# A change to a kernel

A Trainium2 kernel in Tile for eight cores. Each change is traced through the code before it is run; then its result is given, and at the end why.

## The inputs

From the reference program:

~~~python
kernel_name = 'mk_conv_preact_d2_conv_nchw64_d5a6e7'
~~~

The reference program's inputs, by name, type and shape, before any split over the cores:

~~~text
x: bfloat16 [8, 64, 256, 256]
L0_conv_w_LL: bfloat16 [64, 64]
L0_conv_b_LL: bfloat16 [64]
L0_conv_w_LH: bfloat16 [64, 64]
L0_conv_b_LH: bfloat16 [64]
L0_conv_w_HL: bfloat16 [64, 64]
L0_conv_b_HL: bfloat16 [64]
L0_conv_w_HH: bfloat16 [64, 64]
L0_conv_b_HH: bfloat16 [64]
L1_conv_weights1: bfloat16 [64, 64, 32, 32]
L1_conv_weights2: bfloat16 [64, 64, 32, 32]
~~~

## The kernel

This version passes the check below.

~~~python
import math
import ml_dtypes
import numpy as np
from concourse import bass, mybir
from concourse.libnrt import ArmIdentity
from concourse.kernels.custom_comms.operand import get_peer_info
_CORES = ("core_a", "core_b", "hbm")
_RANK_ARM = {a.logical: a for a in (ArmIdentity(k, n=128) for k in range(128))}
BF = mybir.dt.bfloat16
F32 = mybir.dt.float32
ALU = mybir.AluOpType
ACT = mybir.ActivationFunctionType
NB = 8
XR = 6
def input_shard_spec():
    return {
        "x": (None, None, _CORES, None),
        "L1_conv_weights1": (None, None, None, _CORES),
        "L1_conv_weights2": (None, None, None, _CORES),
    }
def _tables():
    n = np.arange(256)
    end = (n == 0) | (n == 255)
    eps_n = np.where(end, 1.0, 2.0)
    low = np.arange(32)
    kk = np.concatenate([low, 224 + low])
    eps_k = np.where((kk == 0) | (kk == 255), 1.0, 2.0)
    cos_l = np.cos(np.pi * n[:, None] * low[None, :] / 255.0)
    cos_k = np.cos(np.pi * n[:, None] * kk[None, :] / 255.0)
    dwf = eps_n[:, None] * cos_l
    dw = np.stack([dwf, dwf[n ^ 1]], 1).reshape(2, 128, 64).transpose(1, 0, 2)
    dh = (eps_n[:, None] * cos_k).reshape(128, 2, 64)
    ck = (cos_k * eps_k[None, :]).T.reshape(2, 2, 16, 128, 2).transpose(1, 0, 2, 4, 3)
    cl = (cos_l * np.where(low == 0, 1.0, 2.0)[None, :]).T
    bf = ml_dtypes.bfloat16
    sgn = np.array([1.0, -1.0])
    mix = np.zeros((2, 64, 2, 2, 2, 64), np.float32)
    bc = np.zeros((4, 2, 2), np.float32)
    for s2 in range(2):
        for a in range(2):
            for eh in range(2):
                for ew in range(2):
                    mix[s2, :, a, eh, ew, :] = 0.25 * sgn[s2 * eh] * sgn[a * ew] * np.eye(64)
                    bc[2 * a + s2, eh, ew] = 0.5 * sgn[s2 * eh] * sgn[a * ew]
    w1 = np.zeros((128, 774), np.float32)
    w1[:, 0:512] = mix.reshape(128, 512)
    w1[:, 512:640] = np.eye(128)
    w1[:4, 640:644] = bc.reshape(4, 4)
    w2 = np.zeros((128, 640), np.float32)
    w1[:, 646:774] = dw.reshape(128, 128)
    w2[:, 0:128] = dh.reshape(128, 128)
    w2[:64, 128:384] = ck.reshape(64, 256)
    w2[:32, 384:640] = cl
    f = np.zeros((128, 260), np.float32)
    p = np.arange(128)
    f[:, 0:128] = ((p[:, None] % 64) // 2 == (p[None, :] % 64) // 2)
    for q in range(128):
        if q % 32 < 16:
            f[q, 128 + q % 2] = 1.0 / 32.0
            f[q, 130 + q % 2] = 1.0 / (32.0 * 4096.0)
    same = (p[:, None] % 64) == (p[None, :] % 64)
    f[:, 132:260] = 255.0 * 255.0 * same * np.where((p[:, None] >= 64) & (p[None, :] >= 64), -1.0, 1.0)
    dc = np.zeros((8, 128, 2), np.float32)
    dc[0, :, 1] = 1.0
    dc[0, :64, 0] = 510.0 * 510.0
    return w1.astype(bf), w2.astype(bf), f, dc
def kernel(tc, ins, outs):
    nc = tc.nc
    out = outs[0]
    x = ins["x"]
    pid = nc.partition_id()
    t_w1, t_w2, t_f, t_dc = _tables()
    d_w1 = nc.inline_tensor(t_w1, name="tab_w1")
    d_w2 = nc.inline_tensor(t_w2, name="tab_w2")
    d_f = nc.inline_tensor(t_f, name="tab_f")
    d_dc = nc.inline_tensor(t_dc, name="tab_dc")
    with (
        tc.tile_pool(name="cst", bufs=1) as cst,
        tc.tile_pool(name="wk", bufs=2) as wk,
        tc.tile_pool(name="one", bufs=1) as one,
        tc.tile_pool(name="pb", bufs=2, space=bass.MemoryType.PSUM) as pb,
        tc.tile_pool(name="ps", bufs=2, space=bass.MemoryType.PSUM) as ps,
    ):
        w1t = cst.tile([128, 774], BF, name="w1t")
        w2t = cst.tile([128, 640], BF, name="w2t")
        fc = cst.tile([128, 260], F32, name="fc")
        dcm = cst.tile([128, 2], F32, name="dcm")
        wl1 = cst.tile([128, 64, 128], BF, name="wl1")
        wm = cst.tile([128, 2, 128], F32, name="wm")
        wsum = cst.tile([128, 128], F32, name="wsum")
        bconst = cst.tile([128, 2], F32, name="bconst")
        wn = cst.tile([128, 2, 64], BF, name="wn")
        eps_t = cst.tile([128, 1], F32, name="eps_t")
        b4 = cst.tile([4, 64], BF, name="b4")
        csrc = cst.tile([1, 64], BF, name="csrc")
        cdst = cst.tile([8, NB, 64], BF, name="cdst")
        xb = [cst.tile([128, 16, 256], BF, name=f"xb{i}") for i in range(XR)]
        slots_d = cst.tile([128, 3, 4096], BF, name="slots_d")
        slots_x = [cst.tile([128, 4, 4096], BF, name=f"slots_x{i}") for i in range(2)]
        sg = [cst.tile([16, 4, 128], F32, name=f"sg{i}") for i in range(2)]
        yr = [cst.tile([128, 4, 2, 64], BF, name=f"yr{i}") for i in range(4)]
        gall = [cst.tile([128, 16, 2, 64], BF, name=f"gall{i}") for i in range(3)]
        tz = [cst.tile([128, 64, 2, 2], BF, name=f"tz{i}") for i in range(2)]
        acc = [cst.tile([128, 2, 8], F32, name=f"acc{i}") for i in range(2)]
        mix = w1t[:, 0:512].rearrange("p (a e f) -> p a e f", a=2, e=2)
        idb = w1t[:, 512:640]
        bcf = w1t[0:4, 640:644].rearrange("p (h d) -> p h d", h=2)
        dw = w1t[:, 646:774].rearrange("p (c l) -> p c l", c=2)
        dh = w2t[:, 0:128].rearrange("p (d k) -> p d k", d=2)
        ck = w2t[0:64, 128:384].rearrange("p (d u) -> p d u", d=2)
        cl = w2t[:, 384:640]
        gm = fc[:, 0:128]
        wmode = wl1
        def load_x(b, n=1):
            t = xb[b % XR]
            s = 16 // n
            for j in range(n):
                for d in range(2):
                    nc.sync.dma_start(
                        out=t[64 * d : 64 * d + 64, s * j : s * j + s],
                        in_=x[b].rearrange("c (u d) w -> d c u w", d=2)[d][:, s * j : s * j + s],
                    )
        nc.gpsimd.memset(eps_t[:], 1e-5)
        warm = cst.tile([128, 1], F32, name="warm")
        nc.scalar.activation(out=warm[:], in_=eps_t[:], func=ACT.Sqrt)
        load_x(0, 2)
        for s, nm in enumerate("LL LH HL HH".split()):
            nc.gpsimd.dma_start(out=wn[64 * (s % 2) : 64 * (s % 2) + 64, s // 2], in_=ins["L0_conv_w_" + nm][:, :])
            nc.gpsimd.dma_start(out=b4[s : s + 1, :], in_=ins["L0_conv_b_" + nm][:].rearrange("(p o) -> p o", p=1))
        nc.gpsimd.dma_start(out=dcm[:], in_=d_dc[bass.ds(pid, 1), :, :].rearrange("r p o -> p (r o)"))
        nc.sync.dma_start(out=fc[:], in_=d_f[:, :])
        nc.sync.dma_start(out=w1t[:], in_=d_w1[:, :])
        load_x(1, 2)
        nc.sync.dma_start(out=w2t[:], in_=d_w2[:, :])
        def behind(ap):
            nc.sync.keepalive_nop([nc.sync.lower_ap(ap)])
        raw = [xb[XR - 2], xb[XR - 1]]
        prev = w2t[:]
        for o in range(2):
            for h, nm in enumerate(("L1_conv_weights1", "L1_conv_weights2")):
                behind(prev)
                prev = raw[o][64 * h : 64 * h + 64]
                nc.sync.dma_start(out=prev, in_=ins[nm][:, 32 * o : 32 * o + 32].rearrange("i o k l -> i o (k l)"))
        for b in range(2, XR - 2):
            for d in range(2):
                behind(prev)
                prev = xb[b][64 * d : 64 * d + 64]
                nc.sync.dma_start(out=prev, in_=x[b].rearrange("c (u d) w -> d c u w", d=2)[d])
        for i in range(2):
            nc.gpsimd.memset(tz[i][:], 0.0)
            nc.gpsimd.memset(acc[i][:], 0.0)
        nc.gpsimd.memset(csrc[:], 0.0)
        for i in range(3):
            nc.vector.memset(gall[i][:], 0.0)
        recv = [t[:] for t in (slots_d, *slots_x, *sg, *yr, *gall, cdst)]
        with (
            tc.collective(replica_groups=[list(range(8))], shared_outs=recv, sems=10 * NB) as cc,
            tc.manual_schedule(engines={mybir.EngineType.PE, mybir.EngineType.DVE, mybir.EngineType.Activation, mybir.EngineType.Pool, mybir.EngineType.SP}),
        ):
            e1, e2, ey, e3, ec, ls, pd0, pd1, px0, px1 = (cc.sems[i * NB : (i + 1) * NB] for i in range(10))
            flight = []
            spec, corr, xts, st6, st1, st2, aw, mrs, biases, pdct, fs, fts = ({} for _ in range(12))
            def stats_send(st, b, which, sem):
                pst = ps.tile([128, 512], F32, name="sm")
                nc.tensor.matmul(pst[0:2, 0:128], lhsT=st[:], rhs=gm, start=True, stop=True)
                so = wk.tile([2, 128], F32, name=f"so{which}")
                nc.vector.tensor_copy(out=so[:], in_=pst[0:2, 0:128])
                dst = sg[which][:, b % 4, :]
                n = cc.remote_dma_broadcast_einops(dst, so[:], remote_sem=sem, repeat="R p f -> S (R p) f")
                cc.wait_inc(sem, n, acquire=[dst])
            def busy(dst, n):
                for _ in range(n):
                    nc.tensor.matmul(dst, lhsT=idb, rhs=w1t[:, 0:512], start=True, stop=True)
            got = {}
            def stats_recv(*what):
                pst = ps.tile([128, 512], F32, name="sm")
                n = len(what)
                ms = wk.tile([128, n, 2], F32, name=f"ms{n}", bufs=3)
                r = wk.tile([128, n], F32, name=f"r{n}", bufs=3)
                for i, (b, which) in enumerate(what):
                    sel = fc[0:16, 128 + 2 * which : 130 + 2 * which]
                    nc.tensor.matmul(pst[:, 2 * i : 2 * i + 2], lhsT=sg[which][:, b % 4, :], rhs=sel, start=True, stop=True)
                    got[b, which] = (ms[:, i, 0:1], r[:, i : i + 1])
                nc.vector.tensor_copy(out=ms[:].rearrange("p n s -> p (n s)"), in_=pst[:, 0 : 2 * n])
                nc.vector.tensor_tensor(out=r[:], in0=ms[:, :, 0], in1=ms[:, :, 0], op=ALU.mult)
                nc.vector.tensor_tensor(out=r[:], in0=r[:], in1=ms[:, :, 1], op=ALU.min)
                nc.vector.tensor_tensor(out=r[:], in0=ms[:, :, 1], in1=r[:], op=ALU.subtract)
                nc.scalar.activation(out=r[:], in_=r[:], func=ACT.Sqrt, bias=eps_t[:], scale=1.0)
                def finish():
                    nc.vector.reciprocal(out=r[:], in_=r[:])
                return finish
            def T(b, i):
                t = xb[b % XR]
                uh, wc = divmod(i, 2)
                if i == 0:
                    spec[b] = wk.tile([128, 2, 4, 8, 16], BF, name="spec", bufs=3)
                xt = one.tile([128, 8, 128], BF, name="xt", bufs=4)
                xts[b, i] = xt
                pt = pb.tile([128, 8, 128], BF, name="pt")
                for u in range(8):
                    nc.tensor.transpose(pt[:, u], t[:, 8 * uh + u, 128 * wc : 128 * wc + 128], idb)
                if wc and b:
                    nc.vector.tensor_copy(out=xt[:], in_=pt[:])
                else:
                    nc.scalar.copy(out=xt[:], in_=pt[:])
            def D(b, uh):
                sp = spec[b]
                pd_ = ps.tile([128, 512], F32, name="sm")
                pv = pd_[:].rearrange("p (u f) -> p u f", u=8)
                for u in range(8):
                    for wc in range(2):
                        nc.tensor.matmul(pv[:, u], lhsT=xts[b, 2 * uh + wc][:, u, :], rhs=dw[:, wc], start=wc == 0, stop=wc == 1)
                for i in range(2):
                    nc.scalar.copy(
                        out=sp[:, i, :, :, 8 * uh : 8 * uh + 8],
                        in_=pd_[:].rearrange("p (u t s j) -> p t j s u", u=8, t=2, s=8)[:, i])
            def bn(b, n=1):
                if b >= NB:
                    return
                t = xb[b % XR]
                if b not in st6:
                    st6[b] = (wk.tile([128, 8, 6], F32, name="st6"), [])
                tile, seen = st6[b]
                for _ in range(n):
                    i = len(seen)
                    seen.append(i)
                    nc.vector.bn_stats(out=tile[:, i, :], in_=t[:, 2 * i : 2 * i + 2, :].rearrange("p u w -> p (u w)"))
            def aggr(b):
                if b >= NB:
                    return
                tile, seen = st6[b]
                assert len(seen) == 8
                st = st1[b] = wk.tile([128, 2], F32, name="st1")
                nc.vector.bn_aggr(out=st[:], in_=tile[:].rearrange("p a b -> p (a b)"))
                nc.vector.scalar_tensor_tensor(out=st[:, 1:2], in0=st[:, 0:1], scalar=st[:, 0:1], in1=st[:, 1:2], op0=ALU.mult, op1=ALU.add)
            def E1(b):
                if b < NB:
                    stats_send(st1[b], b, 0, e1[b])
            def prep_weights():
                pst = ps.tile([128, 512], F32, name="sm")
                pw = pst[:, 0:256].rearrange("p (e h o) -> p e h o", e=2, h=2)
                for dy in range(2):
                    for eh in range(2):
                        for a in range(2):
                            nc.tensor.matmul(pw[64 * dy : 64 * dy + 64, :, eh ^ dy, :], lhsT=wn[:, a, :], rhs=mix[:, a, eh, :], start=a == 0, stop=a == 1)
                for h in range(2):
                    nc.tensor.matmul(pst[64 * h : 64 * h + 64, 256:258], lhsT=b4[:], rhs=bcf[:, h, :], start=True, stop=True)
                nc.scalar.copy(out=wm[:].rearrange("p a b -> p (a b)"), in_=pst[:, 0:256])
                nc.scalar.copy(out=bconst[:], in_=pst[:, 256:258])
                nc.gpsimd.tensor_tensor(out=wsum[:], in0=wm[:, 0], in1=wm[:, 1], op=ALU.add)
            def scale(b):
                mean, r = got[b, 0]
                a = aw[b] = wk.tile([128, 2, 128], BF, name="a")
                nc.vector.tensor_scalar(out=a[:], in0=wm[:], scalar1=r, scalar2=None, op0=ALU.mult)
                mr = mrs[b] = wk.tile([128, 1], F32, name="mr")
                nc.vector.tensor_tensor(out=mr[:], in0=mean, in1=r, op=ALU.mult)
            def shift(b):
                pst = ps.tile([128, 512], F32, name="sm")
                nc.tensor.matmul(pst[:, 0:1], lhsT=wsum[:], rhs=mrs[b][:], start=True, stop=True)
                bias = biases[b] = wk.tile([128, 2], F32, name="bias")
                nc.vector.tensor_scalar(out=bias[:], in0=bconst[:], scalar1=pst[:, 0:1], scalar2=None, op0=ALU.subtract)
            def G(b, g):
                if b >= NB:
                    return
                a, bias, ac, t = aw[b], biases[b], acc[b % 2], xb[b % XR]
                xv = t[:, 4 * g : 4 * g + 4, :].rearrange("p u (v d) -> p d u v", d=2)
                bigs = [pb.tile([128, 512], F32, name="big", bufs=4) for _ in range(2)]
                for dx in range(2):
                    for k in range(2):
                        nc.tensor.matmul(bigs[dx][:], lhsT=a[:, dx ^ k, :], rhs=xv[:, k], start=k == 0, stop=(k == 1 and dx == 0))
                    if dx:
                        nc.tensor.matmul(bigs[dx][:], lhsT=idb, rhs=xv[:, dx], start=False, stop=True)
                for dx in range(2):
                    src = bigs[dx][:].rearrange("p (u v) -> p u v", u=4)
                    ao = ac[:, 0, 2 * g + dx : 2 * g + dx + 1]
                    if dx:
                        nc.scalar.activation(out=xv[:, dx], in_=src, func=ACT.Identity, bias=bias[:, dx : dx + 1], scale=1.0, accum_out=ao)
                    else:
                        nc.vector.scalar_tensor_tensor(out=xv[:, dx], in0=src, scalar=bias[:, dx : dx + 1], in1=xv[:, dx], op0=ALU.add, op1=ALU.add, accum_out=ao)
            def sq(b, g, dve=False):
                if b >= NB:
                    return
                t, ac = xb[b % XR], acc[b % 2]
                v = t[:, 4 * g : 4 * g + 4, :].rearrange("p u w -> p (u w)")
                if dve:
                    junk = one.tile([128, 1024], BF, name="xt", bufs=4)
                    nc.vector.scalar_tensor_tensor(out=junk[:], in0=v, scalar=1.0, in1=v, op0=ALU.mult, op1=ALU.mult, accum_out=ac[:, 1, g : g + 1])
                else:
                    junk = one.tile([128, 1024], BF, name="junk")
                    nc.scalar.activation(out=junk[:], in_=v, func=ACT.Square, accum_out=ac[:, 1, g : g + 1])
            def mixed(b):
                if b >= NB:
                    return
                a, sp = aw[b], spec[b]
                py = ps.tile([128, 512], F32, name="sm")
                for j in range(4):
                    o = py[:, 128 * j : 128 * j + 128]
                    z0, z1 = (sp[:, i, j].rearrange("p s u -> p (s u)") for i in range(2))
                    nc.tensor.matmul(o, lhsT=z0, rhs=a[:, 0, :], start=True, stop=False)
                    nc.tensor.matmul(o, lhsT=z1, rhs=a[:, 1, :], start=False, stop=False)
                    nc.tensor.matmul(o, lhsT=z0, rhs=idb, start=False, stop=True)
                ys = wk.tile([128, 512], BF, name="ys")
                nc.vector.tensor_copy(out=ys[:], in_=py[:])
                n = cc.remote_dma_broadcast_einops(
                    yr[b % 4][:].rearrange("p j d o -> p (j d o)"), ys[:], remote_sem=ey[b],
                    rearrange="R (S u) f -> S (R u) f", sizes={"S": 8, "u": 16})
                cc.wait_inc(ey[b], n, acquire=[yr[b % 4][:]])
            def fix(b):
                if b >= NB:
                    return
                pst = ps.tile([128, 512], F32, name="sm")
                for dx in range(2):
                    nc.tensor.matmul(pst[:, 0:1], lhsT=fc[:, 132:260], rhs=biases[b][:, dx : dx + 1], start=dx == 0, stop=dx == 1)
                corr[b] = wk.tile([128, 1], F32, name="corr", bufs=3)
                nc.vector.tensor_scalar(out=corr[b][:], in0=pst[:, 0:1], scalar1=dcm[:, 1:2], scalar2=None, op0=ALU.mult)
            def total(b):
                if b >= NB:
                    return
                st = st2[b] = wk.tile([128, 2], F32, name="st2")
                nc.vector.tensor_reduce(out=st[:], in_=acc[b % 2][:], op=ALU.add, axis=mybir.AxisListType.X)
            def E2(b):
                if b < NB:
                    stats_send(st2[b], b, 1, e2[b])
            def dct(b):
                y = yr[b % 4]
                pst = pdct[b] = ps.tile([128, 512], F32, name="sm")
                for l in range(4):
                    for h in range(2):
                        for d in range(2):
                            nc.tensor.matmul(
                                pst[64 * h : 64 * h + 64, 32 * l : 32 * l + 32],
                                lhsT=y[:, l, d, :], rhs=dh[:, d, 32 * h : 32 * h + 32],
                                start=d == 0, stop=d == 1)
            def norm(b):
                mean, r = got[b, 1]
                pst = pdct[b]
                md = wk.tile([128, 1], F32, name="md")
                nc.vector.scalar_tensor_tensor(out=md[:], in0=mean, scalar=dcm[:, 0:1], in1=corr[b][:], op0=ALU.mult, op1=ALU.subtract)
                z = tz[b % 2]
                zv = z[:].rearrange("p (k l) m h -> p k l m h", l=4)
                for h in range(2):
                    q = slice(64 * h, 64 * h + 64)
                    src = pst[q, 0:128].rearrange("p (l m k) -> p k l m", l=4, m=2)
                    nc.vector.tensor_scalar(out=zv[q, :, :, :, h], in0=src, scalar1=r[q], scalar2=None, op0=ALU.mult)
                for h, (m, mm, c) in enumerate(((0, 0, 0), (60, 1, 31))):
                    q = slice(64 * h, 64 * h + 64)
                    nc.vector.tensor_scalar(out=z[q, m, mm, h : h + 1], in0=pst[q, c : c + 1], scalar1=md[q], scalar2=r[q], op0=ALU.subtract, op1=ALU.mult)
            def modes(b, warm=2):
                z = tz[b % 2]
                pf = ps.tile([128, 512], F32, name="sm")
                busy(pf[:], warm)
                for m in range(64):
                    nc.tensor.matmul(pf[:, 4 * m : 4 * m + 4], lhsT=wmode[:, m, :], rhs=z[:, m].rearrange("p m h -> p (m h)"), start=True, stop=True)
                f = fs[b] = wk.tile([128, 4, 4, 16], BF, name="f")
                nc.vector.tensor_copy(out=f[:], in_=pf[:, 0:256].rearrange("p (k l j) -> p l j k", k=16, l=4))
            def turn(b):
                f = fs[b]
                ptt = pb.tile([128, 8, 128], BF, name="pt")
                for l in range(4):
                    nc.tensor.transpose(ptt[0:64, l, :], f[:, l].rearrange("p j k -> p (j k)"), idb)
                ft = fts[b] = wk.tile([64, 4, 64], BF, name="ft")
                tv = ptt[:, 0:4, :].rearrange("p l (o m) -> p m l o", m=2)
                nc.vector.tensor_copy(out=ft[0:32], in_=tv[0:32, 0])
                nc.scalar.copy(out=ft[32:64], in_=tv[32:64, 1])
            def rows(b, warm=0):
                ft = fts[b]
                pg = ps.tile([128, 512], F32, name="sm")
                busy(pg[:], warm)
                gs = wk.tile([128, 2, 4, 64], BF, name="gs")
                for d in range(2):
                    nc.tensor.matmul(pg[:, 256 * d : 256 * d + 256], lhsT=ck[:, d, :], rhs=ft[:].rearrange("p l o -> p (l o)"), start=True, stop=True)
                nc.scalar.copy(out=gs[:, 0].rearrange("p l o -> p (l o)"), in_=pg[:, 0:256])
                nc.vector.tensor_copy(out=gs[:, 1].rearrange("p l o -> p (l o)"), in_=pg[:, 256:512])
                ga = gall[b % 3]
                if b:
                    nc.gpsimd.keepalive_nop([nc.gpsimd.lower_ap(gall[(b - 1) % 3][0:32])])
                if b >= 2:
                    nc.gpsimd.clobber_nop([nc.gpsimd.lower_ap(gall[(b + 1) % 3][0:32])])
                n = 0
                for d in range(2):
                    n += cc.remote_dma_broadcast_einops(
                        ga[0:32, :, d, :], gs[:, d], remote_sem=e3[b],
                        rearrange="R (S u) l o -> S (R l) u o", sizes={"S": 8, "u": 16})
                cc.wait_inc(e3[b], n, acquire=[ga[0:32]])
            def s4(b, g):
                t = xb[b % XR]
                ga = gall[b % 3]
                for h in range(2):
                    big = pb.tile([128, 2, 256], F32, name="big", bufs=4)
                    for i in range(2):
                        u = 4 * g + 2 * h + i
                        if h:
                            nc.tensor.matmul(big[:, i, :], lhsT=idb, rhs=t[:, u, :], start=True, stop=False)
                        nc.tensor.matmul(big[:, i, :], lhsT=ga[:, u].rearrange("p d o -> p (d o)"), rhs=cl, start=h == 0, stop=True)
                    dst = t[:, 4 * g + 2 * h : 4 * g + 2 * h + 2, :]
                    if h:
                        nc.scalar.copy(out=dst, in_=big[:])
                    else:
                        nc.vector.tensor_tensor(out=dst, in0=big[:], in1=dst, op=ALU.add)
            def credit(b):
                nc.gpsimd.clobber_nop([nc.gpsimd.lower_ap(slots_d[:]), nc.gpsimd.lower_ap(slots_x[b % 2][:])])
                n = cc.remote_dma_broadcast_einops(cdst[:, b, :], csrc[:], remote_sem=ec[b], repeat="R p f -> S (R p) f")
                cc.wait_inc(ec[b], n, acquire=[cdst[:, b, :]])
                nc.gpsimd.clobber_nop([nc.gpsimd.lower_ap(cdst[:, b, :])])
            def write(b, src, r, u0, u1):
                us = 0.091 * (u1 - u0)
                for d in range(2):
                    ahead, k = 0.0, len(flight)
                    while k and ahead < 3.0:
                        k -= 1
                        ahead += flight[k][1]
                    if ahead >= 3.0 and k:
                        nc.sync.clobber_nop([nc.sync.lower_ap(flight[k - 1][0])])
                    dst = out[b].rearrange("o (r u d) w -> r d o u w", r=8, d=2)[r, d][:, u0:u1]
                    part = src[64 * d : 64 * d + 64]
                    flight.append((part, us))
                    nc.sync.dma_start(out=dst, in_=part, cond=pid == 0)
            def peer(base, r):
                return get_peer_info(_RANK_ARM[base + r].pa, _RANK_ARM[base].pa)
            def sent(b, r, base):
                cc.wait_inc(ls[b], 2 * peer(base, r).peer_dma_mask.bit_count(), acquire_for_writing=[xb[b % XR][:]], block_collective=True)
            def send(b, h):
                t = xb[b % XR]
                flat = t[:].rearrange("p u w -> p (u w)")
                sx = slots_x[b % 2]
                w = slice(2048 * h, 2048 * h + 2048)
                sd, px = (pd0, pd1)[h][b], (px0, px1)[h][b]
                for arm in tc.SwitchCoreId([mybir.EngineType.Pool], n=128):
                    r = arm.logical % 8
                    base = arm.logical - r
                    if r:
                        if h == 0 and b >= 2:
                            sent(b - 2, r, base)
                        p = peer(base, r)
                        dst, sem = (slots_d[:, r - 1, w], sd) if r < 4 else (sx[:, r - 4, w], px)
                        cc.remote_dma(dst, flat[:, w], remote_sem=sem, local_sem=ls[b], pid=p.peer_pid, routing_id=p.peer_routing_id, dma_engine_mask=p.peer_dma_mask)
                    else:
                        got = [sum(peer(base, q).peer_dma_mask.bit_count() for q in qs) for qs in (range(1, 4), range(4, 8))]
                        cc.wait_inc(sd, got[0], acquire=[slots_d[:, :, w]])
                        cc.wait_inc(px, got[1], acquire=[sx[:, :, w]])
            def writes(b):
                t = xb[b % XR]
                sx = slots_x[b % 2]
                def part(tile, i, h):
                    return tile[:, i, 2048 * h : 2048 * h + 2048].rearrange("p (u w) -> p u w", u=8)
                for h in range(2):
                    write(b, t[:, 8 * h : 8 * h + 8], 0, 8 * h, 8 * h + 8)
                for h in range(2):
                    for r in range(1, 4):
                        write(b, part(slots_d, r - 1, h), r, 8 * h, 8 * h + 8)
                    if b == 0:
                        for r in range(4, 8):
                            write(b, part(sx, r - 4, h), r, 8 * h, 8 * h + 8)
                if b:
                    for h in range(2):
                        for r in range(4, 8):
                            write(b, part(sx, r - 4, h), r, 8 * h, 8 * h + 8)
            def spread(eng, o, i0, i1):
                v = raw[o][:].rearrange("p u w -> p (u w)").rearrange("p (c q) -> p q c", q=64)
                for i in range(i0, i1):
                    dst, src = wl1[:, 8 * i : 8 * i + 8, 64 * o : 64 * o + 64], v[:, 8 * i : 8 * i + 8]
                    if eng is nc.scalar:
                        nc.scalar.copy(out=dst, in_=src)
                    else:
                        eng.tensor_copy(out=dst, in_=src)
            def tail(b):
                if 2 <= b and b - 2 + XR < NB:
                    load_x(b - 2 + XR)
                writes(b)
            def ready(b):
                if b < NB:
                    stats_recv((b, 0))()
                    scale(b)
            prep_weights()
            bn(0, 8)
            T(0, 0)
            T(0, 1)
            aggr(0)
            E1(0)
            T(0, 2)
            D(0, 0)
            T(0, 3)
            bn(1, 3)
            fin = stats_recv((0, 0))
            D(0, 1)
            fin()
            scale(0)
            spread(nc.gpsimd, 0, 0, 8)
            warmup = pb.tile([128, 512], F32, name="big", bufs=4)
            busy(warmup[:], 4)
            shift(0)
            G(0, 0)
            bn(1)
            sq(0, 0)
            G(0, 1)
            bn(1)
            G(0, 2)
            sq(0, 1, True)
            G(0, 3)
            sq(0, 2)
            sq(0, 3, True)
            total(0)
            E2(0)
            mixed(0)
            fix(0)
            spread(nc.scalar, 1, 0, 5)
            spread(nc.vector, 1, 5, 8)
            bn(1, 3)
            aggr(1)
            T(1, 0)
            dct(0)
            E1(1)
            fin = stats_recv((0, 1))
            T(1, 1)
            fin()
            norm(0)
            for b in range(XR - 2, XR):
                load_x(b)
            modes(0, 3)
            T(1, 2)
            bn(2)
            turn(0)
            D(1, 0)
            fin = stats_recv((1, 0))
            rows(0)
            fin()
            scale(1)
            shift(1)
            G(1, 0)
            sq(1, 0)
            T(1, 3)
            bn(2)
            s4(0, 0)
            s4(0, 1)
            send(0, 0)
            s4(0, 2)
            s4(0, 3)
            send(0, 1)
            tail(0)
            D(1, 1)
            G(1, 1)
            sq(1, 1)
            T(2, 0)
            mixed(1)
            G(1, 2)
            bn(2, 2)
            T(2, 1)
            G(1, 3)
            sq(1, 2)
            bn(2, 4)
            aggr(2)
            D(2, 0)
            sq(1, 3)
            fix(1)
            total(1)
            E2(1)
            T(2, 2)
            E1(2)
            T(2, 3)
            bn(3, 4)
            D(2, 1)
            ready(2)
            shift(2)
            for b in range(1, NB):
                n, m = b + 1, b + 2
                p = m < NB
                G(n, 0)
                fin = stats_recv((b, 1))
                dct(b)
                bn(m)
                G(n, 1)
                fin()
                norm(b)
                sq(n, 0)
                p and T(m, 0)
                bn(m)
                modes(b)
                p and T(m, 1)
                bn(m)
                turn(b)
                G(n, 2)
                rows(b)
                sq(n, 1)
                p and D(m, 0)
                mixed(n)
                bn(m)
                G(n, 3)
                p and aggr(m)
                p and T(m, 2)
                sq(n, 2)
                p and E1(m)
                fix(n)
                bn(m + 1)
                sq(n, 3)
                s4(b, 0)
                p and T(m, 3)
                total(n)
                bn(m + 1)
                s4(b, 1)
                E2(n)
                credit(b)
                send(b, 0)
                bn(m + 1)
                s4(b, 2)
                p and D(m, 1)
                s4(b, 3)
                send(b, 1)
                tail(b)
                bn(m + 1)
                p and ready(m)
                p and shift(m)
            for arm in tc.SwitchCoreId([mybir.EngineType.Pool], n=128):
                r = arm.logical % 8
                if r:
                    for b in range(NB - 2, NB):
                        sent(b, r, arm.logical - r)
~~~

## The check

Each version is built for the chip and then run in the instruction-level simulator with its race detector on. The run must end, and the outputs must be finite and agree with the reference within bounds. A version can fail by a data race, a semaphore race, a deadlock, NaN or inf, wrong values, a read of memory that it has not written, or a refusal by the build. The simulator fills memory that was never written with NaN and refuses most reads of bytes that still belong to an earlier tile. Tile gives a tile its slot at its first write; tiles of one tag take their slots in the order in which the code first writes them, while other ready work may be reordered; a deadlock over slots is found when the kernel is built. The race detector takes semaphore waits and drains, with what follows from them, as order. Queue order serves between TensorE's matmuls and transposes, except in the row-tile case below; on another engine it does not order a compute instruction's write after an earlier compute instruction's read, whatever the distance. It also counts as data races, when nothing orders them, two engines on one PSUM bank and 32-partition quadrant, reads included; two matmuls from different row tiles of one tiling mode into one bank and quadrant; and two Pool instructions in which different Q7 cores both read or both write the same 16 partitions, the cores being counted from each operand's start partition. A wait on an engine's compute instruction covers its earlier compute instructions. Most reads of SBUF or PSUM bytes last written under another tensor's name are refused, padding included.

## Change 1, to the kernel above

~~~diff
--- before.py
+++ after.py
@@ -141,7 +141,7 @@
                 behind(prev)
                 prev = raw[o][64 * h : 64 * h + 64]
                 nc.sync.dma_start(out=prev, in_=ins[nm][:, 32 * o : 32 * o + 32].rearrange("i o k l -> i o (k l)"))
-        for b in range(2, XR - 2):
+        for b in range(2, 3):
             for d in range(2):
                 behind(prev)
                 prev = xb[b][64 * d : 64 * d + 64]
@@ -159,7 +159,7 @@
         ):
             e1, e2, ey, e3, ec, ls, pd0, pd1, px0, px1 = (cc.sems[i * NB : (i + 1) * NB] for i in range(10))
             flight = []
-            spec, corr, xts, st6, st1, st2, aw, mrs, biases, pdct, fs, fts = ({} for _ in range(12))
+            spec, corr, xts, st6, st1, st2, aw, mrs, biases, pdct, fs, fts, grp, tps, fin = ({} for _ in range(15))
             def stats_send(st, b, which, sem):
                 pst = ps.tile([128, 512], F32, name="sm")
                 nc.tensor.matmul(pst[0:2, 0:128], lhsT=st[:], rhs=gm, start=True, stop=True)
@@ -190,20 +190,28 @@
                     nc.vector.reciprocal(out=r[:], in_=r[:])
                 return finish
             def T(b, i):
+                if b >= NB:
+                    return
                 t = xb[b % XR]
                 uh, wc = divmod(i, 2)
                 if i == 0:
                     spec[b] = wk.tile([128, 2, 4, 8, 16], BF, name="spec", bufs=3)
                 xt = one.tile([128, 8, 128], BF, name="xt", bufs=4)
                 xts[b, i] = xt
-                pt = pb.tile([128, 8, 128], BF, name="pt")
+                pt = tps[b, i] = pb.tile([128, 8, 128], BF, name="pt")
                 for u in range(8):
                     nc.tensor.transpose(pt[:, u], t[:, 8 * uh + u, 128 * wc : 128 * wc + 128], idb)
-                if wc and b:
+            def Tc(b, i):
+                if b >= NB:
+                    return
+                xt, pt = xts[b, i], tps.pop((b, i))
+                if i % 2 and b:
                     nc.vector.tensor_copy(out=xt[:], in_=pt[:])
                 else:
                     nc.scalar.copy(out=xt[:], in_=pt[:])
             def D(b, uh):
+                if b >= NB:
+                    return
                 sp = spec[b]
                 pd_ = ps.tile([128, 512], F32, name="sm")
                 pv = pd_[:].rearrange("p (u f) -> p u f", u=8)
@@ -255,6 +263,8 @@
                 mr = mrs[b] = wk.tile([128, 1], F32, name="mr")
                 nc.vector.tensor_tensor(out=mr[:], in0=mean, in1=r, op=ALU.mult)
             def shift(b):
+                if b >= NB:
+                    return
                 pst = ps.tile([128, 512], F32, name="sm")
                 nc.tensor.matmul(pst[:, 0:1], lhsT=wsum[:], rhs=mrs[b][:], start=True, stop=True)
                 bias = biases[b] = wk.tile([128, 2], F32, name="bias")
@@ -262,14 +272,20 @@
             def G(b, g):
                 if b >= NB:
                     return
-                a, bias, ac, t = aw[b], biases[b], acc[b % 2], xb[b % XR]
+                a, t = aw[b], xb[b % XR]
                 xv = t[:, 4 * g : 4 * g + 4, :].rearrange("p u (v d) -> p d u v", d=2)
-                bigs = [pb.tile([128, 512], F32, name="big", bufs=4) for _ in range(2)]
+                bigs = grp[b, g] = [pb.tile([128, 512], F32, name="big", bufs=4) for _ in range(2)]
                 for dx in range(2):
                     for k in range(2):
                         nc.tensor.matmul(bigs[dx][:], lhsT=a[:, dx ^ k, :], rhs=xv[:, k], start=k == 0, stop=(k == 1 and dx == 0))
                     if dx:
                         nc.tensor.matmul(bigs[dx][:], lhsT=idb, rhs=xv[:, dx], start=False, stop=True)
+            def Ge(b, g):
+                if b >= NB:
+                    return
+                bias, ac, t = biases[b], acc[b % 2], xb[b % XR]
+                xv = t[:, 4 * g : 4 * g + 4, :].rearrange("p u (v d) -> p d u v", d=2)
+                bigs = grp.pop((b, g))
                 for dx in range(2):
                     src = bigs[dx][:].rearrange("p (u v) -> p u v", u=4)
                     ao = ac[:, 0, 2 * g + dx : 2 * g + dx + 1]
@@ -467,68 +483,80 @@
                 if 2 <= b and b - 2 + XR < NB:
                     load_x(b - 2 + XR)
                 writes(b)
-            def ready(b):
+            def ask(b, which):
                 if b < NB:
-                    stats_recv((b, 0))()
-                    scale(b)
+                    fin[b, which] = stats_recv((b, which))
+            def know(b, which):
+                if b < NB:
+                    fin[b, which]()
+                    if which:
+                        norm(b)
+                    else:
+                        scale(b)
             prep_weights()
             bn(0, 8)
             T(0, 0)
+            Tc(0, 0)
             T(0, 1)
+            Tc(0, 1)
             aggr(0)
             E1(0)
             T(0, 2)
+            Tc(0, 2)
             D(0, 0)
             T(0, 3)
+            Tc(0, 3)
             bn(1, 3)
-            fin = stats_recv((0, 0))
+            ask(0, 0)
             D(0, 1)
-            fin()
-            scale(0)
+            know(0, 0)
             spread(nc.gpsimd, 0, 0, 8)
             warmup = pb.tile([128, 512], F32, name="big", bufs=4)
             busy(warmup[:], 4)
             shift(0)
-            G(0, 0)
-            bn(1)
-            sq(0, 0)
-            G(0, 1)
-            bn(1)
-            G(0, 2)
-            sq(0, 1, True)
-            G(0, 3)
-            sq(0, 2)
-            sq(0, 3, True)
+            for g in range(4):
+                G(0, g)
+                Ge(0, g)
+                sq(0, g, g == 3)
+                if g < 3:
+                    bn(1)
             total(0)
             E2(0)
             mixed(0)
+            behind(yr[0][:])
+            load_x(3)
             fix(0)
-            spread(nc.scalar, 1, 0, 5)
-            spread(nc.vector, 1, 5, 8)
-            bn(1, 3)
+            T(1, 0)
+            spread(nc.vector, 1, 0, 6)
+            Tc(1, 0)
+            spread(nc.scalar, 1, 6, 8)
+            bn(1, 2)
             aggr(1)
-            T(1, 0)
+            T(1, 1)
+            ask(0, 1)
             dct(0)
+            know(0, 1)
             E1(1)
-            fin = stats_recv((0, 1))
-            T(1, 1)
-            fin()
-            norm(0)
-            for b in range(XR - 2, XR):
-                load_x(b)
-            modes(0, 3)
-            T(1, 2)
-            bn(2)
+            behind(sg[0][:, 1, :])
+            load_x(4)
+            modes(0, 5)
+            Tc(1, 1)
             turn(0)
             D(1, 0)
-            fin = stats_recv((1, 0))
+            bn(2)
+            T(1, 2)
+            Tc(1, 2)
+            ask(1, 0)
             rows(0)
-            fin()
-            scale(1)
+            know(1, 0)
+            behind(gall[0][0:32])
+            load_x(5)
             shift(1)
+            T(1, 3)
+            Tc(1, 3)
             G(1, 0)
+            Ge(1, 0)
             sq(1, 0)
-            T(1, 3)
             bn(2)
             s4(0, 0)
             s4(0, 1)
@@ -537,78 +565,136 @@
             s4(0, 3)
             send(0, 1)
             tail(0)
+            G(1, 1)
             D(1, 1)
-            G(1, 1)
+            Ge(1, 1)
+            bn(2)
+            G(1, 2)
+            mixed(1)
             sq(1, 1)
-            T(2, 0)
-            mixed(1)
-            G(1, 2)
-            bn(2, 2)
-            T(2, 1)
+            Ge(1, 2)
+            bn(2)
             G(1, 3)
             sq(1, 2)
-            bn(2, 4)
+            Ge(1, 3)
+            bn(2, 2)
+            sq(1, 3)
+            T(2, 0)
+            Tc(2, 0)
+            total(1)
+            bn(2, 2)
+            E2(1)
             aggr(2)
+            fix(1)
+            E1(2)
+            T(2, 1)
+            Tc(2, 1)
+            bn(3, 2)
             D(2, 0)
-            sq(1, 3)
-            fix(1)
-            total(1)
-            E2(1)
+            ask(1, 1)
+            dct(1)
+            know(1, 1)
+            ask(2, 0)
+            modes(1)
             T(2, 2)
-            E1(2)
+            know(2, 0)
+            turn(1)
+            Tc(2, 2)
+            shift(2)
+            G(2, 0)
+            Ge(2, 0)
+            rows(1)
+            sq(2, 0)
             T(2, 3)
-            bn(3, 4)
+            Tc(2, 3)
+            bn(3, 2)
+            G(2, 1)
+            Ge(2, 1)
+            sq(2, 1)
             D(2, 1)
-            ready(2)
-            shift(2)
-            for b in range(1, NB):
+            for g in range(4):
+                s4(1, g)
+                if g == 1:
+                    credit(1)
+                    send(1, 0)
+            send(1, 1)
+            tail(1)
+            mixed(2)
+            G(2, 2)
+            Ge(2, 2)
+            bn(3, 2)
+            sq(2, 2)
+            G(2, 3)
+            Ge(2, 3)
+            bn(3, 2)
+            sq(2, 3)
+            aggr(3)
+            E1(3)
+            total(2)
+            T(3, 0)
+            Tc(3, 0)
+            E2(2)
+            T(3, 1)
+            Tc(3, 1)
+            fix(2)
+            bn(4, 4)
+            D(3, 0)
+            ask(3, 0)
+            know(3, 0)
+            shift(3)
+            for b in range(2, NB):
                 n, m = b + 1, b + 2
-                p = m < NB
                 G(n, 0)
-                fin = stats_recv((b, 1))
+                ask(b, 1)
                 dct(b)
+                Ge(n, 0)
                 bn(m)
                 G(n, 1)
-                fin()
-                norm(b)
+                know(b, 1)
+                T(m, 0)
+                Tc(m, 0)
+                Ge(n, 1)
+                modes(b)
                 sq(n, 0)
-                p and T(m, 0)
-                bn(m)
-                modes(b)
-                p and T(m, 1)
-                bn(m)
+                T(m, 1)
                 turn(b)
+                Tc(m, 1)
                 G(n, 2)
                 rows(b)
+                Ge(n, 2)
                 sq(n, 1)
-                p and D(m, 0)
+                bn(m, 2)
+                D(m, 0)
                 mixed(n)
+                G(n, 3)
                 bn(m)
-                G(n, 3)
-                p and aggr(m)
-                p and T(m, 2)
+                aggr(m)
+                Ge(n, 3)
                 sq(n, 2)
-                p and E1(m)
+                T(m, 2)
+                E1(m)
+                sq(n, 3)
+                Tc(m, 2)
+                s4(b, 0)
                 fix(n)
                 bn(m + 1)
-                sq(n, 3)
-                s4(b, 0)
-                p and T(m, 3)
+                T(m, 3)
                 total(n)
-                bn(m + 1)
+                Tc(m, 3)
                 s4(b, 1)
                 E2(n)
                 credit(b)
                 send(b, 0)
+                ask(m, 0)
                 bn(m + 1)
                 s4(b, 2)
-                p and D(m, 1)
+                know(m, 0)
+                D(m, 1)
                 s4(b, 3)
+                shift(m)
+                bn(m + 1, 2)
                 send(b, 1)
                 tail(b)
-                bn(m + 1)
-                p and ready(m)
-                p and shift(m)
             for arm in tc.SwitchCoreId([mybir.EngineType.Pool], n=128):
                 r = arm.logical % 8
                 if r:
~~~

### Trace

1. Hunks in order.
 - Preload loop `range(2, 3)`: only xb[2] is loaded early.
 - Dict list: 15 dicts, new `grp`, `tps`, `fin`.
 - `T` splits into `T` (transposes into a `pt` bank) and `Tc` (copy into an `xt` slot). `T`, `Tc`, `D` and `shift` gain `b >= NB` guards.
 - `G` splits into `G` (matmuls into two `big` banks) and `Ge` (evacuation into xb, accumulators).
 - `ready` becomes `ask` (stats into `sm`, `ms1`, `r1`) and `know` (reciprocal, then `scale` or `norm`).
 - Prologue for batches 0 and 1: reordered, with three `behind(...)` nops on SP before `load_x(3)`, `load_x(4)`, `load_x(5)`.
 - Batch 1's trip is peeled out of the loop, with batch 2's and part of batch 3's stages. The loop starts at b=2 in a new order.

2. Preload. Is xb[3] read before its load? `load_x(3)` stands after `mixed(0)`. The first reader is `bn(3, 2)`, after `E1(2)`. Data is there under the tile's own name. raw[0] and raw[1] are xb[4] and xb[5]. `load_x(4)` follows `spread(nc.gpsimd, 0, 0, 8)`, and `load_x(5)` follows `spread(nc.vector, 1, 0, 6)` and `spread(nc.scalar, 1, 6, 8)`, which together cover 0..7. Those reads precede the overwriting DMA in code, so the dependency is tracked.

3. The SP nops. Can SP hang, or can a peer overwrite bytes that a nop still names? `behind(yr[0][:])` waits for `mixed(0)`'s arrival, `behind(sg[0][:, 1, :])` for E1(1)'s, `behind(gall[0][0:32])` for rows(0)'s. None of these sends needs xb[3..5] as x data, so no cycle forms. Overwriting: yr[0] is next written by a peer's `mixed(4)`, which needs aw[4], hence this core's E1(4), hence xb[4], whose load SP issues after the nop. sg[0] index 1 is next written by E1(5); on the peer's PE that stands after G(4,0), with the same dependence. gall[0] is guarded by the Pool `clobber_nop` of rows(2). Ordered.

4. `pt`, two bufs. Main loop: T(m,0), Tc(m,0), T(m,1), `turn(b)`, Tc(m,1). At `turn` the live banks are T(m,1)'s and `ptt`; T(m,0)'s was freed by Tc(m,0). No third is demanded. In the prologue T(1,1) stays open over `modes(0, 5)`, which uses `sm`, not `pt`. Closes.

5. `big`, four bufs. Each G opens two. Main: G(n,0), Ge(n,0), G(n,1), Ge(n,1), G(n,2), Ge(n,2), G(n,3), Ge(n,3): at most two unevacuated by code order. `s4` comes when none is open. Prologue: G(1,1), D(1,1), Ge(1,1), G(1,2), mixed, Ge(1,2). Closes.

6. `sm`, two bufs. Does the bank held by `pdct` block? Trip b: `ask(b, 1)` takes one and reads it at once; `dct` takes the second; `know` runs `norm`, which reads it; `modes` takes the first again. In the prologue `ask(1, 1)`, `dct(1)`, `know(1, 1)`, `ask(2, 0)` follow the same pattern. No third is needed while two wait. Closes.

7. bn counts, since `aggr` asserts 8. Batch 1: 3+3+2 = 8. Batch 2: 1+1+1+1+2+2 = 8. Batch 3: 2+2+2+2 = 8. Batch 4: `bn(4, 4)` plus loop 1+2+1 = 8. Later m: 1+1+2 from the preceding trip plus 4 = 8. Guards end at NB. All assertions hold.

8. Does any transpose read rows after `Ge` changed them? T(2,3) stands after Ge(2,0). T(2,3) has uh=1 and reads u 8..15; Ge(2,0) writes u 0..3. G(2,2), which touches u 8..11, comes after T(2,3). T(1,3) stands before G(1,0). Closes.

9. Small tiles: `a`, `mr` and `bias` have two slots. know(3,0) reuses aw[1], last read by `mixed(1)`, which is earlier. know(m,0) reuses aw[b], whose `mixed` ran one trip before. `corr` has three slots with at most two live. Closes.

10. `spec`, three bufs. Which D calls fill each batch? `D(b, uh)` writes `sp[:, i, :, :, 8 * uh : 8 * uh + 8]`, so both uh values are needed for u 0..15.
 - Batch 0: D(0,0), D(0,1).
 - Batch 1: D(1,0), D(1,1).
 - Batch 2: D(2,0), D(2,1).
 - Batch 3: T(3,0), T(3,1) and D(3,0) precede the loop.
 - Loop trip b=2 has n=3, m=4: its calls are T(4,0..3), D(4,0), D(4,1). Trip b=3 does batch 5; the last trip that calls them is b=5, for batch 7.

11. Is batch 3's second half anywhere? It would need T(3,2), T(3,3) and D(3,1). The peeled part ends `D(3, 0)`, `ask(3, 0)`, `know(3, 0)`, `shift(3)`, then the loop. In the loop every T and D takes m, first value 4. No printed line calls them. The earlier loop began at b=1 with m=3 and produced all four T(3,·) and both D(3,·); peeling that trip dropped three of them.

12. Consequence. Trip b=2 runs `mixed(n)` with n=3: `z0, z1 = (sp[:, i, j].rearrange("p s u -> p (s u)") ...)` takes all 16 u for each s. For spec[3], u 0..7 come from D(3,0); u 8..15 have no writer. The slot is spec[0]'s: three bufs, first writes by batches 0, 1, 2, then 3. The bytes at u 8..15 were last written by D(0,1) under spec[0], and still belong to that earlier tile. The TensorE matmul's read as lhsT is refused.

13. Remaining places. `xt` at four slots: junk in `sq(0, 3, True)` comes after D(0,1), and each later reuse follows its D. `credit(1)` waits for tail(0)'s writes, whose inputs are all earlier. At b=7 (n=8, m=9) every call on n or m is guarded, `ask` and `know` too.

14. Weighing. Slots, nops, counts and bank orders close. The one fault is spec[3]'s missing upper half, met on every schedule at `mixed(3)`. No deadlock or race precedes it. Were the read allowed, batch 3 would use batch 0's spectra, but the stale read comes first. Forecast: the simulator stops at a read of bytes that still hold another tile's data.

Verdict before the run: it reads memory that it has not written, or goes out of bounds (chance of passing: 3 in 100).

### Result

The version read memory that it had not written, or went out of bounds.

~~~text
concourse.bass_interp.WorkerFailure: Worker process crashed during simulation: 1 (exit code 1), 2 (exit code 1), 3 (exit code 1), 4 (exit code 1), 5 (exit code 1), 6 (exit code 1), 7 (exit code 1), 8 (exit code 1)
Worker 1 raised RuntimeError: Attempt to read data for sbuf tensor spec_1857 (id: 118) accessed memory that's potentially conflicting with
- spec_222 (line 198, id: 43)
(The other workers' errors are in this exception's `raised`, and on stderr.)
~~~

## Trying a fix

Steps 10 to 12 found this fault. `spec_222` is spec[0] and `spec_1857` is spec[3] on its reused slot, read by `mixed(3)` while only `D(3, 0)` has written it. A repair must supply T(3,2) and T(3,3) before `G(3, 2)`'s rows change, and their copies and D(3,1) before `mixed(3)`; before the loop suffices.

~~~diff
--- before.py
+++ after.py
@@ -640,4 +640,9 @@
             bn(4, 4)
             D(3, 0)
+            T(3, 2)
+            Tc(3, 2)
+            T(3, 3)
+            Tc(3, 3)
+            D(3, 1)
             ask(3, 0)
             know(3, 0)
~~~

Both halves of spec[3] are then written before `mixed(3)`, from rows that `Ge(3, g)` has not changed. The two new `xt` tiles reuse slots last read by D(2,1), each `pt` bank is copied out at once, and D(3,1) needs one `sm` bank while none is held. The remaining risk is a race that the refused read hid, chiefly at the three SP nops on peer-written buffers; their order through the loads appears to hold. Chance of passing: 84 in 100.

The patched version passed the check.

The run confirms that `mixed(3)` reads a fully written tile and that no race, deadlock or wrong value lay behind the refused read; the patched version was not run on a chip. It cures the fault and gives up no part of the change, although the matmuls of `ask(3, 0)` now queue behind the 16 added transposes and `D(3, 1)`. The run does not test the three SP nops alone. The listed calls show no other batch short of a half.

## Why change 1 failed

The deciding rule, that most reads of bytes still belonging to an earlier tile are refused, a matmul's read here included, comes from the check as stated and from its message. Before the change, trip b=1 with `m` equal to 3 protected these lines: it ran `T(m, 2)`, `T(m, 3)` and `D(m, 1)` ahead of the next trip's `mixed(n)`. A chip would be harmed: by the code, batch 3's `ys` would mix in leftover spectra from batch 0 (not run).

The trace in hindsight. The forecast was right. Steps 10 to 12 decided it. Step 7's counts recount to 8 for batches 1 to 4.
Step 3's order for sg[0] index 1 holds: in trip b=3, n is 4 and m is 5, so the peer's PE runs `G(4, 0)` before `E1(5)`, and that needs this core's E1(4), whose data is xb[4].
Step 9 is false in one detail: aw[1] is not last read by `mixed(1)` but by `G(1, 3)`, which stands after it and also takes its weights from `aw[b]`. `G(1, 3)` too is earlier than `know(3, 0)`, so the step's conclusion holds. The first run left the nops of step 3 unsettled; the patched version keeps those lines and passed, so in the simulator they raised no race and no deadlock.

To carry over. When a software-pipelined loop has its first trip peeled off, list every stage call for each batch across prologue, peeled code and loop, and check that each part of a tile that a later instruction reads is written before that read.
